# A change to a kernel

A Trainium2 kernel in raw Bass. Each change is traced through the code before it is run; then its result is given, and at the end why.

## The inputs

From the reference program:

~~~python
kernel_name = 'mk_decoder_preln_d1_seqx_r8_756cb6'
~~~

The reference program's inputs, by name, type and shape:

~~~text
x: float32 [4, 256, 256]
ctx_1024: float32 [4, 256, 128]
L0_attn_Wq: float32 [256, 2048]
L0_attn_Wk: float32 [256, 2048]
L0_attn_Wv: float32 [256, 2048]
L0_attn_Wb: float32 [256, 16]
L0_attn_bb: float32 [16]
L0_attn_Wg: float32 [256, 2048]
L0_attn_Wo: float32 [2048, 256]
L0_attn_qconv_w: float32 [2048, 4]
L0_attn_qconv_b: float32 [2048]
L0_attn_kconv_w: float32 [2048, 4]
L0_attn_kconv_b: float32 [2048]
L0_attn_qn_w: float32 [128]
L0_attn_qn_b: float32 [128]
L0_attn_kn_w: float32 [128]
L0_attn_kn_b: float32 [128]
L0_xattn_Wq: float32 [128, 128]
L0_xattn_bq: float32 [128]
L0_xattn_Wk: float32 [128, 128]
L0_xattn_bk: float32 [128]
L0_ffn_gate_weight: float32 [16, 256]
L0_ffn_e_score_correction_bias: float32 [16]
L0_ffn_gate_w: float32 [16, 128, 256]
L0_ffn_up_w: float32 [16, 128, 256]
L0_ffn_down_w: float32 [16, 256, 128]
L0_ffn_sh_gate_w: float32 [256, 256]
L0_ffn_sh_up_w: float32 [256, 256]
L0_ffn_sh_down_w: float32 [256, 256]
~~~

## The kernel

This version passes the check below. Parts that the changes do not touch are left out, as marked.

~~~python
import math
from contextlib import ExitStack
import concourse.bass as bass
from concourse import mybir
F32 = mybir.dt.float32
F32R = mybir.dt.float32r
I32 = mybir.dt.int32
ALU = mybir.AluOpType
ACT = mybir.ActivationFunctionType
AX = mybir.AxisListType
P = 128
B, L, D = 4, 256, 256
T = B * L
TT = T // P
KT = D // P
N = 512
NCH = T // N
BPC = N // L
H = 16
G = 4
NG = H // G
NP = H // 2
PW = 2 * P
RT = TT * 16
# ... lines 25 to 27 left out
E_ROUTED, E_SHARED = 16, 2
E_ALL = E_ROUTED + E_SHARED
# ... lines 30 to 37 left out
def c_values(g, k):
    n = G * g + k if isinstance(g, int) else None
    if n is not None and n < 2:
        return 2 + 8 * n
    return g * (C_HEAD * G) + (C_HEAD * k - 2)
def c_project(g, k):
    last = isinstance(g, int) and G * g + k == H - 1
    return c_values(g, k) + (0 if last else 2)
def c_scores(g, k):
    first = isinstance(g, int) and G * g + k < 2
# ... lines 48 to 59 left out
    def __init__(self, eng, sem, body=0):
        self.eng, self.sem, self.n, self.g, self.body = eng, sem, 0, 0, body
# ... lines 62 to 73 left out
def decoder_layer(nc, x_in, ctx_in, xw_in, xb_in, wb_in, bb_in, w_in, prm_in, wv_in, wo_in,
# ... lines 75 to 78 left out
    with ctx:
        def sb(name, cols, dt=F32, parts=P):
            return ctx.enter_context(nc.sbuf_tensor(name, [parts, cols], dt))
        def sem(name):
            return ctx.enter_context(nc.semaphore(name))
# ... lines 84 to 86 left out
        xT_hi = sb("xT_hi", KT * T, F32R)
        xT_lo = sb("xT_lo", KT * T, F32R)
# ... lines 89 to 91 left out
        w_raw = sb("w_raw", 2 * 3 * D)
        w_hi = sb("w_hi", 2 * 3 * D, F32R)
        w_lo = sb("w_lo", 2 * 3 * D, F32R)
        prm = sb("prm", G * 2 * PRM)
        wv_raw = sb("wv_raw", 2 * KT * PW)
        wv_hi = sb("wv_hi", 2 * KT * PW, F32R)
        wv_lo = sb("wv_lo", 2 * KT * PW, F32R)
        wo_raw = sb("wo_raw", 2 * D)
        wo_hi = sb("wo_hi", 2 * 2 * D, F32R)
        wo_lo = sb("wo_lo", 2 * 2 * D, F32R)
# ... lines 102 to 108 left out
        gate = sb("gate", G * T)
# ... lines 110 to 112 left out
        gated_hi = sb("gated_hi", G * T, F32R)
        gated_lo = sb("gated_lo", G * T, F32R)
# ... lines 115 to 140 left out
        more, same, before, tile_start = (raw[:, i * RT:(i + 1) * RT] for i in range(4))
        top8 = raw[:, 4 * RT:4 * RT + 8 * TT]
        rw_hi, rw_lo = wv_hi[:, 0:KT * H], wv_lo[:, 0:KT * H]
        routeT = gate[0:E_ROUTED, T:2 * T]
        scoreT = gate[0:E_ROUTED, 2 * T:3 * T]
# ... lines 146 to 154 stand in the diff
        p_acc = bank[2:6]
        mix_acc = bank[6:8] + bank[4:6]
        energy = (bank[0], bank[1], bank[0], bank[6])
# ... lines 158 to 161 left out
        ld_w = [sem(f"ld_w{i}") for i in range(2)]
        ld_prm = [sem(f"ld_prm{i}") for i in range(G)]
        ld_wv = [sem(f"ld_wv{i}") for i in range(2)]
        ld_route = [sem(f"ld_route{i}") for i in range(2)]
        a_full, a_copied, gate_drained = sem("a_full"), sem("a_copied"), sem("gate_drained")
        t_full, t_drained = sem("t_full"), sem("t_drained")
        c_full, c_drained = sem("c_full"), sem("c_drained")
        w_hi_ready, w_lo_ready = sem("w_hi_ready"), sem("w_lo_ready")
        wv_hi_ready, wv_lo_ready = sem("wv_hi_ready"), sem("wv_lo_ready")
        down_hi_ready, down_lo_ready = sem("down_hi_ready"), sem("down_lo_ready")
        wo_hi_ready, wo_lo_ready = sem("wo_hi_ready"), sem("wo_lo_ready")
        gated_hi_ready, gated_lo_ready = sem("gated_hi_ready"), sem("gated_lo_ready")
        p_full, p_added = sem("p_full"), sem("p_added")
# ... lines 175 to 184 left out
        x_mix_full, x_mixed = sem("x_mix_full"), sem("x_mixed")
        b_full, b_ready, b_tok_full, b_tok_ready = (
            sem("b_full"), sem("b_ready"), sem("b_tok_full"), sem("b_tok_ready"))
        b_lo_ready, r_lo_ready = sem("b_lo_ready"), sem("r_lo_ready")
        obet_ready, dmask_ready = sem("obet_ready"), sem("dmask_ready")
# ... lines 190 to 196 stand in the diff
        y_full, y_added = sem("y_full"), sem("y_added")
        block = ctx.enter_context(nc.Block())
        @block.sync
        def _(sp):
            for c in range(NCH):
                sp.dma_start(x[:, c * T:(c + 1) * T], x_in[:, c * T:(c + 1) * T]).then_inc(ld_x[c], 16)
            sp.dma_start(xw, xw_in).then_inc(ld["ctx"], 16)
            sp.dma_start(ctxT, ctx_in).then_inc(ld["ctx"], 16)
            sp.dma_start(xb[:, :], xb_in).then_inc(ld["ctx"], 16)
            sp.dma_start(ident[:, :], ident_in).then_inc(ld["const"], 16)
            sp.dma_start(wb, wb_in).then_inc(ld["beta"], 16)
            sp.dma_start(bb, bb_in).then_inc(ld["beta"], 16)
            def load_weights(g, k):
                s = k % 2
                if not (isinstance(g, int) and G * g + k < 2):
                    sp.wait_ge(w_hi_ready, units(g, k, 1, -1))
                    sp.wait_ge(w_lo_ready, units(g, k, 1, -1))
                n = G * g + k
                sp.dma_start(w_raw[:, s * 3 * D:(s + 1) * 3 * D],
                             w_in[bass.ds(n, 1), :, :].rearrange("a p c -> (a p) c")).then_inc(ld_w[s], 16)
            def load_params(g, k):
                s = k % G
                if not (isinstance(g, int) and G * g + k < G):
                    sp.wait_ge(t_drained, units(g, k - G + 1, 8))
# ... lines 221 to 223 left out
            def load_obet(g, k):
                if not (isinstance(g, int) and G * g + k < 1):
                    sp.wait_ge(decay_ready, units(g, k, 1))
# ... lines 227 to 232 left out
            def load_projection(pair):
                if not (isinstance(pair, int) and pair == 0):
                    sp.wait_ge(wo_lo_ready, pair)
# ... lines 236 to 243 left out
            sp.dma_start(tie[:, :], tie_in).then_inc(ld["tie"], 16)
            sp.wait_ge(obet_ready, 2)
            sp.dma_start(obet_rows, obetT).then_inc(ld["obet_rows"], 16)
            sp.wait_ge(ld["obet_rows"], 16)
            load_obet(0, 0)
            def step(g, k):
                n = G * g + k if isinstance(g, int) else None
                if n is None or n + 2 < H:
                    load_params(g, k + 2)
                if k % 2 == 0:
                    if n is None or n + 2 < H:
                        if n != 0:
                            sp.wait_ge(wv_lo_ready, g * 2 + k // 2)
                        load_values(g * 2 + (k // 2 + 1), (k // 2 + 1) % 2)
                    load_projection(g * 2 + k // 2)
                load_weights(g, k + 3)
                if n is None or n + 1 < H:
                    load_obet(g, k + 1)
            step(0, 0)
            step(0, 1)
            for g in range(NG - 1):
                for k in (2, 3):
                    step(g, k)
                for k in (0, 1):
                    step(g + 1, k)
            for k in (2, 3):
                step(NG - 1, k)
            def load_expert(n, s):
# ... lines 272 to 298 stand in the diff
            sp.wait_ge(ld["out"], 16 * (TT // 2))
        @block.gpsimd
        def _(pool):
            def split_low(g, k):
                s = k % 2
                pool.wait_ge(w_hi_ready, units(g, k, 1, 1))
                if not (isinstance(g, int) and G * g + k < 2):
                    pool.wait_ge(a_full, units(g, k - 1, 6))
                w = slice(s * 3 * D, (s + 1) * 3 * D)
                nc.gpsimd.tensor_tensor(w_lo[:, w], w_raw[:, w], w_hi[:, w].bitcast(F32),
                                        ALU.subtract).then_inc(w_lo_ready, 1)
            def low_values(pair, s):
                w = slice(s * N, (s + 1) * N)
                pool.wait_ge(wv_hi_ready, pair + 1)
                nc.gpsimd.tensor_tensor(wv_lo[:, w], wv_raw[:, w], wv_hi[:, w].bitcast(F32),
                                        ALU.subtract).then_inc(wv_lo_ready, 1)
# ... lines 315 to 320 left out
            def gated_low(g, k, c):
                cc = slice(k % G * T + c * N, k % G * T + (c + 1) * N)
                pool.wait_ge(gated_hi_ready, units(g, k, NCH, c + 1))
                nc.gpsimd.tensor_tensor(gated_lo[:, cc], gated[:, c * N:(c + 1) * N], gated_hi[:, cc].bitcast(F32),
                                        ALU.subtract).then_inc(gated_lo_ready, 1)
            def low_projection(pair, s):
                w = slice(s * 2 * D, (s + 1) * 2 * D)
                pool.wait_ge(wo_hi_ready, pair + 1)
                nc.gpsimd.tensor_tensor(wo_lo[:, w], wo_raw[:, :], wo_hi[:, w].bitcast(F32),
                                        ALU.subtract).then_inc(wo_lo_ready, 1)
# ... lines 331 to 343 left out
            def step(g, k):
                pool.wait_ge(rstd_ready, units(g, k, 1, 1))
                if has(g, k - 1):
                    gated_low(*head(g, k - 1), 0)
                if has(g, k + 1):
                    last_tap(*head(g, k + 1), (1,))
                    last_tap(*head(g, k + 1), (2,))
                low_shared(g, k)
                if has(g, k + 1):
                    last_tap(*head(g, k + 1), (3,))
                if has(g, k - 1):
                    gated_low(*head(g, k - 1), 1)
                if has(g, k + 2):
                    last_tap(*head(g, k + 2), (0,))
                if has(g, k + 1):
                    split_low(*head(g, k + 3))
            step(0, 0)
            step(0, 1)
            for g in range(NG - 1):
                for k in (2, 3):
                    step(g, k)
                for k in (0, 1):
                    step(g + 1, k)
            for k in (2, 3):
                step(NG - 1, k)
            def gate_up_low(n, s):
                w = slice(s * 3 * D, s * 3 * D + 2 * D)
                pool.wait_ge(w_hi_ready, n + H)
                nc.gpsimd.tensor_tensor(w_lo[:, w], w_raw[:, w], w_hi[:, w].bitcast(F32),
# ... lines 373 to 410 stand in the diff
                act.wait_ge(ln_rstd, NCH * i + c + 1)
                for t in (G * c, G * c + 1):
                    nc.scalar.activation(x_norm[:, t * D:(t + 1) * D], x[:, t * D:(t + 1) * D],
                                         ACT.Identity, scale=rstd[:, t:t + 1],
                                         bias=nmr[:, t:t + 1]).then_inc(ln_norm_act, 1)
            def half_out(i, c, dst):
                for kt in range(KT):
                    act.wait_ge(ln_full, (NCH * i + c) * KT + kt + 1)
                    nc.scalar.activation(dst[:, kt * T + c * N:kt * T + (c + 1) * N],
                                         bank[2 * c + kt][:, :], ACT.Copy).then_inc(ln_out, 1)
# ... lines 421 to 425 left out
            nc.scalar.activation(wb_hi, wb, ACT.Copy).then_inc(small_split, 1)
            def high(g, k):
                s = k % 2
                w = slice(s * 3 * D, (s + 1) * 3 * D)
                act.wait_ge(ld_w[s], uses(g, k, 2) * 16)
                if not (isinstance(g, int) and G * g + k < 2):
                    act.wait_ge(a_full, units(g, k - 1, 6))
                nc.scalar.activation(w_hi[:, w], w_raw[:, w], ACT.Copy).then_inc(w_hi_ready, 1)
            def high_values(g, k):
# ... lines 435 to 437 left out
                if not (isinstance(g, int) and G * g + k < 2):
                    act.wait_ge(c_full, c_values(g, k - 2) + 2)
                nc.scalar.activation(wv_hi[:, w], wv_raw[:, w], ACT.Copy).then_inc(wv_hi_ready, 1)
# ... lines 441 to 453 left out
            def gates(g, k, some):
                if isinstance(g, int) and G * g + k == 1:
                    act.wait_ge(ld["obet_rows"], 16)
                for c in some:
                    act.wait_ge(a_full, units(g, k, 6, 4 + c + 1))
                    if not (isinstance(g, int) and G * g + k < G - 1):
                        act.wait_ge(c_full, c_scores(g, k - G + 1) + B)
                    nc.scalar.activation(gate[:, (k % G) * T + c * N:(k % G) * T + (c + 1) * N],
                                         a_ring[c % 2][:, :], ACT.Silu).then_inc(gate_drained, 1)
            def silu(g, k, some):
                for u in some:
                    act.wait_ge(conv_done, units(g, k, 4, u + 1))
                    c = conv_of[k % 2][:, u * N:(u + 1) * N]
                    nc.scalar.activation(c, c, ACT.Silu).then_inc(silu_done, 1)
# ... lines 468 to 478 left out
            def affine(g, k, some):
                for u in some:
                    o = (k % G) * 2 * PRM + (u // NCH) * PRM + TAPS + 1
                    act.wait_ge(t_full, units(g, k, 8, 4 + u + 1))
                    if not (isinstance(g, int) and G * g + k < 1):
                        act.wait_ge(c_full, c_scores(g, k - 1) + B)
                    nc.scalar.activation(qk[:, u * N:(u + 1) * N], t_ring[u][:, :], ACT.Identity,
                                         scale=prm[:, o:o + 1], bias=prm[:, o + 1:o + 2]).then_inc(t_drained, 1)
            def gated_high(g, k, c):
                cc = slice(k % G * T + c * N, k % G * T + (c + 1) * N)
                act.wait_ge(c_drained, c_outputs(g, k) + (c + 1))
                nc.scalar.activation(gated_hi[:, cc], gated[:, c * N:(c + 1) * N],
                                     ACT.Copy).then_inc(gated_hi_ready, 1)
            def high_projection(pair, s):
                w = slice(s * 2 * D, (s + 1) * 2 * D)
                act.wait_ge(ld["wo"], pair * 16 + 16)
                nc.scalar.activation(wo_hi[:, w], wo_raw[:, :], ACT.Copy).then_inc(wo_hi_ready, 1)
            high(0, 0)
            act.wait_ge(ld_wv[0], 16)
            nc.scalar.activation(wv_hi[:, 0:N], wv_raw[:, 0:N], ACT.Copy).then_inc(wv_hi_ready, 1)
# ... lines 499 to 533 left out
            def context_att(half):
                for i, u in enumerate(att_units[2 * half:2 * half + 2], 2 * half):
                    act.wait_ge(x_attT_full, i + 1)
                    nc.scalar.activation(attT[:, u * N:(u + 1) * N], bank[i % 2][:, :],
                                         ACT.Copy).then_inc(x_attT_ready, 1)
# ... lines 539 to 542 left out
            def step(g, k):
                shared_high(g, k)
                normalise(g, k, (0,))
                normalise(g, k, (1,))
                normalise(g, k, (2,))
                normalise(g, k, (3,))
                affine(g, k, (0,))
                if has(g, k + 1):
                    gates(*head(g, k + 1), (0,))
                affine(g, k, (1,))
                if has(g, k + 1):
                    silu(*head(g, k + 1), (1,))
                    gates(*head(g, k + 1), (1,))
                affine(g, k, (2,))
                affine(g, k, (3,))
                if has(g, k + 1):
                    silu(*head(g, k + 1), (2,))
                    silu(*head(g, k + 1), (3,))
                if has(g, k + 2):
                    first_taps(*head(g, k + 2), (0,))
                if has(g, k - 1):
                    gated_high(*head(g, k - 1), 1)
                if has(g, k + 2):
                    first_taps(*head(g, k + 2), (1,))
                if has(g, k + 1):
                    high(*head(g, k + 3))
                if has(g, k + 2):
                    silu(*head(g, k + 2), (0,))
                    first_taps(*head(g, k + 2), (2,))
                    first_taps(*head(g, k + 2), (3,))
                if has(g, k + 1):
                    gated_high(g, k, 0)
            step(0, 0)
            step(0, 1)
            for g in range(NG - 1):
                for k in (2, 3):
                    step(g, k)
                for k in (0, 1):
                    step(g + 1, k)
            step(NG - 1, 2)
            g, k = NG - 1, 3
            shared_high(g, k)
            normalise(g, k, range(2 * NCH))
# ... lines 586 to 615 stand in the diff
            context_exp((4, 5))
            context_att(0)
            half_norm(1, 0)
# ... lines 619 to 660 stand in the diff
            def norm_factors(tiles, width, first=0):
                st = stats[:, 6 * first:6 * (first + tiles)].rearrange("p (t s) -> p s t", s=6)
                me, m2e, mo, m2o = st[:, 1, :], st[:, 2, :], st[:, 4, :], st[:, 5, :]
                c = slice(first, first + tiles)
                dif = steps.did(nc.vector.tensor_tensor(s_dif[:, c], me, mo, ALU.subtract))
                nc.vector.tensor_tensor(s_var[:, c], m2e, m2o, ALU.add)
                steps.after(dif)
                a = steps.did(nc.vector.scalar_tensor_tensor(
                    out=s_t[:, c], in0=s_dif[:, c], scalar=width / 4.0, in1=s_dif[:, c],
                    op0=ALU.mult, op1=ALU.mult))
# ... lines 671 to 712 left out
            def half_low(i, c):
                for kt in range(KT):
                    cc = slice(kt * T + c * N, kt * T + (c + 1) * N)
                    dve.wait_ge(ln_out, (NCH * i + c) * KT + kt + 1)
                    nc.vector.tensor_tensor(xT_lo[:, cc], bank[2 * c + kt][:, :], xT_hi[:, cc].bitcast(F32),
                                            ALU.subtract).then_inc(ln_split, 1)
# ... lines 719 to 737 left out
            nc.vector.tensor_tensor(wb_lo, wb, wb_hi.bitcast(F32), ALU.subtract).then_inc(b_lo_ready, 1)
# ... lines 739 to 832 left out
            def step(g, k):
                head_factors(g, k)
                if has(g, k - 1):
                    gated_out(*head(g, k - 1), 1)
                if has(g, k + 1):
                    scale_unit(g, k, 0)
                    taps(*head(g, k + 1), 2)
                    taps(*head(g, k + 1), 3)
                    scale_unit(g, k, 1)
                head_decay(g, k)
                if has(g, k - 2):
                    add_unit(g, k, 0)
                if has(g, k + 1):
                    head_stats(*head(g, k + 1), (0,))
                if has(g, k - 2):
                    add_unit(g, k, 1)
                if has(g, k + 1):
                    head_stats(*head(g, k + 1), (1,))
                decayed(g, k, (0,))
                decayed(g, k, (1,))
                if has(g, k + 1):
                    head_stats(*head(g, k + 1), (2,))
                decayed(g, k, (2,))
                if has(g, k + 2):
                    taps(*head(g, k + 2), 0)
                decayed(g, k, (3,))
                if has(g, k + 1):
                    head_stats(*head(g, k + 1), (3,))
                if has(g, k + 2):
                    taps(*head(g, k + 2), 1)
                gated_out(g, k, 0)
# ... lines 864 to 899 left out
            add_half(1, p_full, p_acc, p_added)
# ... lines 901 to 903 left out
            nc.vector.tensor_tensor(rw_lo, rw, rw_hi.bitcast(F32), ALU.subtract).then_inc(r_lo_ready, 1)
            add_half(0, x_mix_full, mix_acc, x_mixed)
            norm_half(2, 0)
            add_half(1, x_mix_full, mix_acc, x_mixed)
# ... lines 908 to 927 stand in the diff
            def spread(ap, n):
                return ap.unsqueeze(2).broadcast_to([P, TT, n])
            def op(*instructions):
# ... lines 931 to 937 stand in the diff
            op(nc.vector.tensor_tensor(by_tile(choice), by_tile(score),
                                       rb.unsqueeze(1).broadcast_to([P, TT, E_ROUTED]), ALU.add))
# ... lines 940 to 956 left out
               nc.vector.tensor_tensor(s4, other, own, ALU.is_equal))
            op(nc.vector.tensor_tensor(s4, s4, lower, ALU.mult))
# ... lines 959 to 972 stand in the diff
            op(ins)
            least = spread(by_tile(top8)[:, :, TOP_K - 1], E_ROUTED)
            op(nc.vector.tensor_tensor(by_tile(more), by_tile(masked), least, ALU.is_gt),
               nc.vector.tensor_tensor(by_tile(same), by_tile(masked), least, ALU.is_equal))
# ... lines 977 to 988 stand in the diff
            op(nc.vector.tensor_scalar(dn, dn, 1e-20, None, ALU.add))
            op(nc.vector.reciprocal(dn, dn))
# ... lines 991 to 1000 stand in the diff
                nc.vector.tensor_tensor(xs, y_acc[u][:, :], xs, ALU.add).then_inc(y_added, 1)
        @block.tensor
        def _(pe):
            def mm(o, l, r, start, stop):
                return nc.tensor.matmul(o, l, r, start=start, stop=stop)
            def mm3(o, l_hi, l_lo, r_hi, r_lo, start, stop, loose=False):
                nc.tensor.matmul(o, l_hi, r_lo, start=start, stop=False, skip_group_check=loose)
                nc.tensor.matmul(o, l_lo, r_hi, start=False, stop=False, skip_group_check=loose)
                return nc.tensor.matmul(o, l_hi, r_hi, start=False, stop=stop, skip_group_check=loose)
# ... lines 1010 to 1030 left out
            def energies(b):
# ... lines 1032 to 1035 left out
                else:
                    pe.wait_ge(c_drained, c_outputs(NG - 1, G - 1) + 1)
# ... lines 1038 to 1070 left out
            def xs_(t_, kt, a, b):
                return t_[:, kt * T + a:kt * T + b]
            def values_of(at, s, units, split, first=0):
                pe.wait_ge(wv_lo_ready, split)
                for i, u in enumerate(units, first):
# ... lines 1076 to 1084 left out
                    ins.then_inc(c_full, 1)
# ... lines 1086 to 1153 left out
            def project_last(h, u):
# ... lines 1155 to 1161 left out
                for j in range(2):
# ... lines 1163 to 1165 left out
                    if h == 0:
                        mm3(o, gated_hi[:, gt], gated_lo[:, gt], wo_hi[:, w], wo_lo[:, w], j == 0, False,
                            loose=True)
# ... lines 1169 to 1190 left out
            def step(g, k):
                if has(g, k + 1):
                    values_unit(g, k, 0)
                    values_unit(g, k, 1)
                to_features(g, k, (0,))
                if has(g, k - 2):
                    project_out(g, k, (0,))
                to_features(g, k, (1,))
                if has(g, k + 1):
                    project_in(*head(g, k + 1), 2, (0,))
                if has(g, k - 2):
                    project_out(g, k, (1,))
                to_features(g, k, (2,))
                if has(g, k + 1):
                    project_in(*head(g, k + 1), 2, (1,))
                to_features(g, k, (3,))
                if has(g, k + 1):
                    to_tokens(*head(g, k + 1), (0,))
                if has(g, k + 2):
                    project_in(*head(g, k + 2), 0, (0,))
                if has(g, k + 1):
                    to_tokens(*head(g, k + 1), (1,))
                scores(g, k, (0,))
                scores(g, k, (1,))
                if has(g, k + 1):
                    to_tokens(*head(g, k + 1), (2,))
                scores(g, k, (2,))
                if has(g, k + 2):
                    project_in(*head(g, k + 2), 0, (1,))
                scores(g, k, (3,))
                if has(g, k + 1):
                    to_tokens(*head(g, k + 1), (3,))
                outputs(g, k, (0,))
                if has(g, k + 2):
                    project_in(*head(g, k + 2), 1, (0,))
                    project_in(*head(g, k + 2), 1, (1,))
                outputs(g, k, (1,))
# ... lines 1228 to 1274 left out
            def router_logits(c):
                pe.wait_ge(r_lo_ready, 1)
                for kt in range(KT):
                    w = slice(kt * H, (kt + 1) * H)
                    ins = mm3(bank[4 + c][0:E_ROUTED, :], rw_hi[:, w], rw_lo[:, w],
# ... lines 1280 to 1347 stand in the diff
    from concourse.bass_utils import run_bass_kernel_spmd
    a = {k: np.asarray(v) for k, v in inputs.items()}
    def tiles(w):
# ... lines 1351 to 1364 left out
    def up(w):
# ... lines 1366 to 1394 left out
~~~

## The check

Each version is built for the chip and then run in the instruction-level simulator with its race detector on. The run must end, and the outputs must be finite and agree with the reference within bounds. A version can fail by a data race, a semaphore race, a deadlock, NaN or inf, wrong values, a read of memory that it has not written, or a refusal by the build. The simulator fills memory that was never written with NaN and refuses most reads of bytes that still belong to an earlier tile.

## Change 1, to the kernel above

~~~diff
--- before.py
+++ after.py
@@ -146,9 +146,18 @@
         wbc = tap0[:, :]
         silu_g = tok
         prod = conv
-        act_w = gate
-        act_hi, act_lo = gated_hi[:, 0:T], gated_lo[:, 0:T]
+        act_hi, act_lo = gated_hi[:, 0:2 * T], gated_lo[:, 0:2 * T]
         wb_hi, wb_lo = act_hi[:, 0:KT * H], act_lo[:, 0:KT * H]
+        def two(n, c):
+            return slice(n % 2 * T + c * N, n % 2 * T + (c + 1) * N)
+        def weighted(n, c):
+            if n <= E_SHARED:
+                return prod[:, two(n, c)]
+            o = n % 2 * 3 * T + c * N
+            return gate[:, o:o + N]
+        def early(n):
+            return (wv_hi[:, 64:64 + 3 * D], wv_lo[:, 64:64 + 3 * D]) if n == 3 else (
+                wo_hi[:, 0:3 * D], wo_lo[:, 0:3 * D])
         bank = [ctx.enter_context(nc.psum_tensor(f"bank{i}", [P, N], F32)) for i in range(8)]
         a_ring, t_ring, c_ring = bank[0:2], bank[2:6], bank[6:8]
         e_ring, y_acc = bank[0:4], bank[4:8]
@@ -190,7 +199,6 @@
         r_full, r_score = sem("r_full"), sem("r_score")
         r_tok_full, r_tok_ready = sem("r_tok_full"), sem("r_tok_ready")
         r_ready, r_tr_full, r_tr_ready = sem("r_ready"), sem("r_tr_full"), sem("r_tr_ready")
-        ones_ready = sem("ones_ready")
         e_full, g_silu, u_prod = sem("e_full"), sem("g_silu"), sem("u_prod")
         e_weighted, e_hi, e_lo = sem("e_weighted"), sem("e_hi"), sem("e_lo")
         e_down = sem("e_down")
@@ -272,27 +280,31 @@
                 m = n + (H - 1)
                 sp.dma_start(w_raw[:, s * 3 * D:(s + 1) * 3 * D],
                              w_in[bass.ds(m, 1), :, :].rearrange("a p c -> (a p) c")).then_inc(ld_w[s], 16)
-            def expert_split(n):
-                sp.wait_ge(down_lo_ready, n - E_SHARED)
             sp.wait_ge(decay_ready, H)
             sp.dma_start(rw, rw_in).then_inc(ld["router"], 16)
             sp.dma_start(rb, rb_in.broadcast_to([P, E_ROUTED])).then_inc(ld["router"], 16)
             sp.wait_ge(w_lo_ready, H + 2)
             load_expert(4, 1)
+            for n in (5, 6):
+                sp.wait_ge(w_lo_ready, n - 2 + H)
+                load_expert(n, 1 - n % 2)
             sp.wait_ge(r_tr_ready, NCH)
             sp.dma_start(route_rows, routeT).then_inc(ld["route_rows"], 16)
             sp.wait_ge(ld["route_rows"], 16)
-            def load_route(e, s, before):
-                sp.wait_ge(e_weighted, before)
+            def load_route(e, s):
+                if not (isinstance(e, int) and e < 2):
+                    sp.wait_ge(e_weighted, e * NCH - NCH)
                 sp.dma_start(wbc[:, s * T:(s + 1) * T],
                              route_rows[bass.ds(e, 1), :].broadcast_to([P, T])).then_inc(ld_route[s], 16)
             for s in range(2):
-                load_route(s, s, NCH * (s + 1))
-            with sp.Fori(0, E_ROUTED // 2 - 1) as r:
+                load_route(s, s)
+            with sp.Fori(0, E_ROUTED // 2 - 2) as r:
                 for s in range(2):
-                    expert_split(r * 2 + (3 + s))
-                    load_expert(r * 2 + (5 + s), s)
-                    load_route(r * 2 + (2 + s), s, r * (2 * NCH) + NCH * (3 + s))
+                    load_route(r * 2 + (2 + s), s)
+                    sp.wait_ge(down_lo_ready, r * 2 + (s + 1))
+                    load_expert(r * 2 + (7 + s), s)
+            for s in range(2):
+                load_route(E_ROUTED - 2 + s, s)
             for u in range(TT // 2):
                 sp.wait_ge(y_added, u + 1)
                 sp.dma_start(out[:, u * N:(u + 1) * N], x[:, u * N:(u + 1) * N]).then_inc(ld["out"], 16)
@@ -373,38 +385,46 @@
                                         ALU.subtract).then_inc(w_lo_ready, 1)
             def down_low(n, s):
                 w = slice(s * 3 * D + 2 * D, (s + 1) * 3 * D)
-                pool.wait_ge(down_hi_ready, n - E_SHARED)
+                pool.wait_ge(down_hi_ready, n - 4)
                 nc.gpsimd.tensor_tensor(w_lo[:, w], w_raw[:, w], w_hi[:, w].bitcast(F32),
                                         ALU.subtract).then_inc(down_lo_ready, 1)
-            def weigh(n, s, first):
-                for c in range(NCH):
-                    pool.wait_ge(u_prod, (n - 1) * NCH + c + 1)
-                    if not first:
-                        pool.wait_ge(e_hi, (n - 2) * NCH + c + 1)
-                        pool.wait_ge(e_lo, (n - 2) * NCH + c + 1)
-                    cc = slice(c * N, (c + 1) * N)
-                    nc.gpsimd.tensor_tensor(act_w[:, cc], prod[:, cc], wbc[:, s * T + c * N:s * T + (c + 1) * N],
-                                            ALU.mult).then_inc(e_weighted, 1)
-            pool.wait_ge(p_added, TT // 2)
-            nc.gpsimd.memset(wbc, 1.0).then_inc(ones_ready, 1)
-            pool.wait_ge(ones_ready, 1)
-            weigh(1, 0, True)
-            gate_up_low(3, 0)
-            weigh(2, 1, False)
-            gate_up_low(4, 1)
-            down_low(3, 0)
-            def step(n, s, left=2):
-                pool.wait_ge(ld_route[s], (n - 1 - s) * 8)
-                weigh(n, s, False)
-                if left > 1:
-                    gate_up_low(n + 2, s)
-                if left > 0:
-                    down_low(n + 1, 1 - s)
-            with pool.Fori(0, E_ROUTED // 2 - 1) as r:
+            def early_low(n):
+                hi, lo = early(n)
+                s = 1 - n % 2
+                pool.wait_ge(w_hi_ready, n + H)
+                nc.gpsimd.tensor_tensor(lo, w_raw[:, s * 3 * D:(s + 1) * 3 * D], hi.bitcast(F32),
+                                        ALU.subtract).then_inc(w_lo_ready, 1)
+            def weigh(n, m, s, c):
+                pool.wait_ge(u_prod, n * NCH + (c + 1 - NCH))
+                if not (isinstance(n, int) and n < 5):
+                    pool.wait_ge(e_hi, n * NCH + (c + 1 - 3 * NCH))
+                    pool.wait_ge(e_lo, n * NCH + (c + 1 - 3 * NCH))
+                nc.gpsimd.tensor_tensor(weighted(m, c), prod[:, two(m, c)],
+                                        wbc[:, s * T + c * N:s * T + (c + 1) * N],
+                                        ALU.mult).then_inc(e_weighted, 1)
+            pool.wait_ge(x_mixed, 1)
+            early_low(3)
+            early_low(4)
+            pool.wait_ge(r_ready, 1)
+            gate_up_low(5, 0)
+            gate_up_low(6, 1)
+            def step(n, m, s, up=True, down=True):
+                pool.wait_ge(ld_route[s], n * 8 - (1 + s) * 8)
+                weigh(n, m, s, 0)
+                if up:
+                    gate_up_low(n + 1, 1 - s)
+                weigh(n, m, s, 1)
+                if down:
+                    down_low(n, s)
+            step(3, 3, 0, False, False)
+            step(4, 4, 1, False, False)
+            step(5, 5, 0, False)
+            step(6, 6, 1)
+            with pool.Fori(0, E_ROUTED // 2 - 3) as r:
                 for s in range(2):
-                    step(r * 2 + (3 + s), s)
-            step(E_ALL - 1, 0, 1)
-            step(E_ALL, 1, 0)
+                    step(r * 2 + (7 + s), 7 + s, s)
+            step(E_ALL - 1, E_ALL - 1, 0)
+            step(E_ALL, E_ALL, 1, False)
         @block.scalar
         def _(act):
             def half_norm(i, c):
@@ -586,30 +606,41 @@
             affine(g, k, range(2 * NCH))
             gated_high(g, k - 1, 1)
             context_exp(range(G))
+            def early_high(n):
+                hi, _ = early(n)
+                s = 1 - n % 2
+                act.wait_ge(ld_w[s], n * 8 + (8 * (H - 1 - s) + 16))
+                if n == 3:
+                    act.wait_ge(c_full, c_values(NG - 1, 2) + 2)
+                else:
+                    act.wait_ge(p_full, TT // 2)
+                nc.scalar.activation(hi, w_raw[:, s * 3 * D:(s + 1) * 3 * D], ACT.Copy).then_inc(w_hi_ready, 1)
             def gate_up_high(n, s):
                 act.wait_ge(ld_w[s], n * 8 + (8 * (H - 1 - s) + 16))
-                act.wait_ge(e_full, n * 4 - 8)
+                if isinstance(n, int) and n < 7:
+                    act.wait_ge(e_full, (n - 4) * 4)
+                else:
+                    act.wait_ge(e_full, n * 4 - 8)
                 w = slice(s * 3 * D, s * 3 * D + 2 * D)
                 nc.scalar.activation(w_hi[:, w], w_raw[:, w], ACT.Copy).then_inc(w_hi_ready, 1)
             def down_high(n, s):
-                act.wait_ge(ld_w[s], n * 8 + (8 * (H - 1 - s) + 16))
                 act.wait_ge(e_down, n - 2)
                 w = slice(s * 3 * D + 2 * D, (s + 1) * 3 * D)
                 nc.scalar.activation(w_hi[:, w], w_raw[:, w], ACT.Copy).then_inc(down_hi_ready, 1)
-            def gate_silu(n, first, chunks=range(NCH)):
+            def gate_silu(n, m, chunks=range(NCH)):
                 for c in chunks:
-                    act.wait_ge(e_full, (n - 1) * 4 + 2 * c + 1)
-                    if not first:
-                        act.wait_ge(u_prod, (n - 2) * NCH + c + 1)
-                    cc = slice(c * N, (c + 1) * N)
-                    nc.scalar.activation(silu_g[:, cc], e_ring[2 * c][:, :], ACT.Silu).then_inc(g_silu, 1)
-            def act_high(n, first):
-                for c in range(NCH):
-                    act.wait_ge(e_weighted, (n - 1) * NCH + c + 1)
-                    if not first:
-                        act.wait_ge(e_down, n - 1)
-                    cc = slice(c * N, (c + 1) * N)
-                    nc.scalar.activation(act_hi[:, cc], act_w[:, cc], ACT.Copy).then_inc(e_hi, 1)
+                    act.wait_ge(e_full, n * 4 + (2 * c - 3))
+                    if not (isinstance(n, int) and n < 3):
+                        act.wait_ge(u_prod, n * NCH + (c + 1 - 3 * NCH))
+                    nc.scalar.activation(silu_g[:, two(m, c)], e_ring[2 * c][:, :], ACT.Silu).then_inc(g_silu, 1)
+            def act_high(n, m, chunks=range(NCH)):
+                for c in chunks:
+                    if m <= E_SHARED:
+                        act.wait_ge(u_prod, (n - 1) * NCH + c + 1)
+                    else:
+                        act.wait_ge(e_weighted, n * NCH + (c + 1 - 3 * NCH))
+                        act.wait_ge(e_down, n - 2)
+                    nc.scalar.activation(act_hi[:, two(m, c)], weighted(m, c), ACT.Copy).then_inc(e_hi, 1)
             act.wait_ge(ld["router"], 32)
             nc.scalar.activation(rw_hi, rw, ACT.Copy).then_inc(small_split, 1)
             context_soft(0)
@@ -619,42 +650,54 @@
             context_exp((6, 7))
             half_out(1, 0, xT)
             context_soft(1)
+            early_high(3)
+            early_high(4)
             context_att(1)
             half_norm(1, 1)
             half_out(1, 1, xT)
             for c in range(NCH):
                 half_norm(2, c)
                 half_out(2, c, xT_hi)
-            for c in range(NCH):
+            def router_scores(c):
                 act.wait_ge(r_full, c + 1)
                 nc.scalar.activation(scoreT[:, c * N:(c + 1) * N], bank[4 + c][0:E_ROUTED, :],
                                      ACT.Sigmoid).then_inc(r_score, 1)
-            gate_silu(1, True, (0,))
+            router_scores(0)
+            gate_silu(1, 1, (0,))
+            router_scores(1)
             act.wait_ge(r_tok_full, 1)
             nc.scalar.activation(score, bank[4][:, 0:TT * E_ROUTED], ACT.Copy).then_inc(r_tok_ready, 1)
-            gate_silu(1, True, (1,))
-            gate_up_high(3, 0)
-            act_high(1, True)
-            gate_silu(2, False)
-            gate_up_high(4, 1)
-            act_high(2, False)
-            down_high(3, 0)
+            gate_silu(1, 1, (1,))
+            act_high(1, 1, (0,))
+            gate_silu(2, 2, (0,))
+            act_high(1, 1, (1,))
+            gate_silu(2, 2, (1,))
+            act_high(2, 2)
+            gate_silu(3, 3)
+            gate_up_high(5, 0)
+            gate_up_high(6, 1)
             for c in range(NCH):
                 act.wait_ge(r_tr_full, c + 1)
                 nc.scalar.activation(routeT[:, c * N:(c + 1) * N], e_ring[2 + c][0:E_ROUTED, :],
                                      ACT.Copy).then_inc(r_tr_ready, 1)
-            def step(n, s, left=2):
-                gate_silu(n, False)
-                if left > 1:
-                    gate_up_high(n + 2, s)
-                act_high(n, False)
-                if left > 0:
-                    down_high(n + 1, 1 - s)
-            with act.Fori(0, E_ROUTED // 2 - 1) as r:
+            def step(n, m, s, up=True):
+                gate_silu(n, m)
+                if up:
+                    gate_up_high(n + 1, 1 - s)
+                act_high(n, m)
+                down_high(n, s)
+            gate_silu(4, 4)
+            act_high(3, 3)
+            gate_silu(5, 5)
+            act_high(4, 4)
+            act_high(5, 5)
+            down_high(5, 0)
+            step(6, 6, 1)
+            with act.Fori(0, E_ROUTED // 2 - 3) as r:
                 for s in range(2):
-                    step(r * 2 + (3 + s), s)
-            step(E_ALL - 1, 0, 1)
-            step(E_ALL, 1, 0)
+                    step(r * 2 + (7 + s), 7 + s, s)
+            step(E_ALL - 1, E_ALL - 1, 0)
+            step(E_ALL, E_ALL, 1, False)
         @block.vector
         def _(dve):
             steps = Steps(dve, dve_step, body=G * 15)
@@ -908,20 +951,22 @@
             half_low(2, 0)
             norm_half(2, 1)
             half_low(2, 1)
-            def u_times(n, first=False, chunks=range(NCH)):
+            def u_times(n, m, chunks=range(NCH)):
                 for c in chunks:
-                    dve.wait_ge(e_full, (n - 1) * 4 + 2 * c + 2)
-                    dve.wait_ge(g_silu, (n - 1) * NCH + c + 1)
-                    if not first:
-                        dve.wait_ge(e_weighted, (n - 2) * NCH + c + 1)
-                    cc = slice(c * N, (c + 1) * N)
-                    nc.vector.tensor_tensor(prod[:, cc], e_ring[2 * c + 1][:, :], silu_g[:, cc],
+                    dve.wait_ge(e_full, n * 4 + (2 * c - 2))
+                    dve.wait_ge(g_silu, n * NCH + (c + 1 - NCH))
+                    if not (isinstance(n, int) and n < 5):
+                        dve.wait_ge(e_weighted, n * NCH + (c + 1 - 5 * NCH))
+                    elif n > E_SHARED:
+                        dve.wait_ge(e_hi, (n - 3) * NCH + c + 1)
+                        dve.wait_ge(e_lo, (n - 3) * NCH + c + 1)
+                    nc.vector.tensor_tensor(prod[:, two(m, c)], e_ring[2 * c + 1][:, :], silu_g[:, two(m, c)],
                                             ALU.mult).then_inc(u_prod, 1)
-            def act_low(n):
-                for c in range(NCH):
-                    dve.wait_ge(e_hi, (n - 1) * NCH + c + 1)
-                    cc = slice(c * N, (c + 1) * N)
-                    nc.vector.tensor_tensor(act_lo[:, cc], act_w[:, cc], act_hi[:, cc].bitcast(F32),
+            def act_low(n, m, chunks=range(NCH)):
+                for c in chunks:
+                    dve.wait_ge(e_hi, n * NCH + (c + 1 - NCH))
+                    nc.vector.tensor_tensor(act_lo[:, two(m, c)], weighted(m, c),
+                                            act_hi[:, two(m, c)].bitcast(F32),
                                             ALU.subtract).then_inc(e_lo, 1)
             def by_tile(ap):
                 return ap.rearrange("p (t e) -> p t e", t=TT)
@@ -931,7 +976,7 @@
                 steps.after(steps.did(instructions[-1]))
             op(nc.vector.memset(tile_start, 1.0))
             nc.vector.memset(by_tile(tile_start)[:, :, 0:1], 0.0)
-            u_times(1, True, (0,))
+            u_times(1, 1, (0,))
             dve.wait_ge(r_tok_ready, 1)
             dve.wait_ge(ld["router"], 32)
             dve.wait_ge(ld["tie"], 16)
@@ -959,14 +1004,14 @@
             op(nc.vector.tensor_tensor(m4, m4, s4, ALU.add))
             op(nc.vector.tensor_reduce(by_tile(gmask), m4, op=ALU.add, axis=AX.X))
             op(nc.vector.tensor_scalar(gmask, gmask, TOPK_GROUP - 0.5, None, ALU.is_lt))
-            u_times(1, True, (1,))
+            u_times(1, 1, (1,))
             gm4 = gmask.unsqueeze(2).broadcast_to([P, TT * EG, EPG])
             k4 = masked.rearrange("p (q e) -> p q e", e=EPG)
             op(nc.vector.tensor_tensor(k4, choice.rearrange("p (q e) -> p q e", e=EPG), gm4, ALU.mult))
             op(nc.vector.tensor_scalar(gmask, gmask, -VERY_NEGATIVE, VERY_NEGATIVE, ALU.mult, ALU.add))
             op(nc.vector.tensor_tensor(k4, k4, gm4, ALU.add))
-            act_low(1)
-            u_times(2, chunks=(0,))
+            u_times(2, 2, (0,))
+            act_low(1, 1)
             for t in range(TT):
                 ins = nc.vector.max(out=top8[:, t * 8:(t + 1) * 8],
                                     in_=masked[:, t * E_ROUTED:(t + 1) * E_ROUTED])
@@ -977,12 +1022,12 @@
             above = gpair[:, 0:TT]
             op(nc.vector.tensor_reduce(above, by_tile(more), op=ALU.add, axis=AX.X),
                nc.vector.tensor_tensor_scan(before, tile_start, same, 0.0, ALU.mult, ALU.add))
-            u_times(2, chunks=(1,))
+            u_times(2, 2, (1,))
             op(nc.vector.tensor_tensor(by_tile(before), by_tile(before), spread(above, E_ROUTED), ALU.add))
             op(nc.vector.tensor_scalar(before, before, TOP_K + 0.5, None, ALU.is_lt))
             op(nc.vector.tensor_tensor(same, same, before, ALU.mult))
             op(nc.vector.tensor_tensor(same, same, more, ALU.add))
-            act_low(2)
+            act_low(2, 2)
             op(nc.vector.tensor_tensor(weight, same, score, ALU.mult))
             dn = denom[:, 0:TT]
             op(nc.vector.tensor_reduce(dn, by_tile(weight), op=ALU.add, axis=AX.X))
@@ -991,10 +1036,18 @@
             op(nc.vector.tensor_scalar(dn, dn, ROUTED_SCALE, None, ALU.mult))
             nc.vector.tensor_tensor(by_tile(weight), by_tile(weight), spread(dn, E_ROUTED),
                                     ALU.mult).then_inc(r_ready, 1)
-            with dve.Fori(0, E_ROUTED // 2) as r:
+            u_times(3, 3)
+            u_times(4, 4)
+            act_low(3, 3)
+            u_times(5, 5)
+            act_low(4, 4)
+            act_low(5, 5)
+            u_times(6, 6)
+            act_low(6, 6)
+            with dve.Fori(0, E_ROUTED // 2 - 2) as r:
                 for s in range(2):
-                    u_times(r * 2 + (3 + s))
-                    act_low(r * 2 + (3 + s))
+                    u_times(r * 2 + (7 + s), 7 + s)
+                    act_low(r * 2 + (7 + s), 7 + s)
             for u in range(TT // 2):
                 dve.wait_ge(y_full, u + 1)
                 xs = x[:, u * N:(u + 1) * N]
@@ -1280,68 +1333,79 @@
                               xs_(xT_hi, kt, c * N, (c + 1) * N), xs_(xT_lo, kt, c * N, (c + 1) * N),
                               kt == 0, kt == KT - 1)
                 ins.then_inc(r_full, 1)
-            def gate_up(n, s, first=False, chunks=range(NCH)):
+            def gate_up(n, s, parts=((0, 0), (0, 1), (1, 0), (1, 1))):
                 pe.wait_ge(w_lo_ready, n + H)
+                hi, lo = w_hi[:, s * 3 * D:(s + 1) * 3 * D], w_lo[:, s * 3 * D:(s + 1) * 3 * D]
+                if isinstance(n, int) and n in (3, 4):
+                    hi, lo = early(n)
+                for c, j in parts:
+                    if not (isinstance(n, int) and n == 1):
+                        pe.wait_ge(g_silu if j == 0 else u_prod, n * NCH + (c + 1 - 2 * NCH))
+                    for kt in range(KT):
+                        o = j * D + kt * P
+                        ins = mm3(e_ring[2 * c + j][:, :], hi[:, o:o + P], lo[:, o:o + P],
+                                  xs_(xT_hi, kt, c * N, (c + 1) * N), xs_(xT_lo, kt, c * N, (c + 1) * N),
+                                  kt == 0, kt == KT - 1)
+                    ins.then_inc(e_full, 1)
+            def down(n, m, s, chunks=range(NCH)):
+                hi, lo = w_hi[:, s * 3 * D:(s + 1) * 3 * D], w_lo[:, s * 3 * D:(s + 1) * 3 * D]
+                if m in (3, 4):
+                    hi, lo = early(m)
+                elif m > 4:
+                    pe.wait_ge(down_lo_ready, n - 4)
+                o = 2 * D
                 for c in chunks:
-                    for j in range(2):
-                        if not first:
-                            pe.wait_ge(g_silu if j == 0 else u_prod, (n - 2) * NCH + c + 1)
-                        for kt in range(KT):
-                            o = s * 3 * D + j * D + kt * P
-                            ins = mm3(e_ring[2 * c + j][:, :], w_hi[:, o:o + P], w_lo[:, o:o + P],
-                                      xs_(xT_hi, kt, c * N, (c + 1) * N), xs_(xT_lo, kt, c * N, (c + 1) * N),
-                                      kt == 0, kt == KT - 1)
-                        ins.then_inc(e_full, 1)
-            def down(n, s, first, last):
-                if not (isinstance(n, int) and n <= E_SHARED):
-                    pe.wait_ge(down_lo_ready, n - E_SHARED)
-                o = s * 3 * D + 2 * D
-                for t in range(TT):
-                    if t % G == 0:
-                        pe.wait_ge(e_lo, (n - 1) * NCH + t // G + 1)
-                    tt = slice(t * P, (t + 1) * P)
-                    ins = mm3(y_acc[t // 2][:, (t % 2) * D:(t % 2 + 1) * D], act_hi[:, tt], act_lo[:, tt],
-                              w_hi[:, o:o + D], w_lo[:, o:o + D], first and t % 2 == 0, last, loose=True)
-                    if last and t % 2:
-                        ins.then_inc(y_full, 1)
-                if not last:
-                    ins.then_inc(e_down, 1)
+                    pe.wait_ge(e_lo, n * NCH + (c + 1 - NCH))
+                    for t in range(G * c, G * (c + 1)):
+                        tt = slice(m % 2 * T + t * P, m % 2 * T + (t + 1) * P)
+                        ins = mm3(y_acc[t // 2][:, (t % 2) * D:(t % 2 + 1) * D], act_hi[:, tt], act_lo[:, tt],
+                                  hi[:, o:o + D], lo[:, o:o + D], m == 1 and t % 2 == 0, m == E_ALL, loose=True)
+                        if m == E_ALL and t % 2:
+                            ins.then_inc(y_full, 1)
+                    if m < E_ALL and c == NCH - 1:
+                        ins.then_inc(e_down, 1)
             half_transpose(2, 0)
             pe.wait_ge(ln_split, KT * NCH + KT)
             router_logits(0)
-            gate_up(1, 0, True, (0,))
+            gate_up(1, 0, ((0, 0),))
             half_transpose(2, 1)
+            gate_up(1, 0, ((0, 1),))
             pe.wait_ge(ln_split, 2 * KT * NCH)
             router_logits(1)
-            gate_up(1, 0, True, (1,))
+            gate_up(1, 0, ((1, 0),))
             pe.wait_ge(r_score, NCH)
             for t in range(TT):
                 ins = nc.tensor.transpose(bank[4][:, t * E_ROUTED:(t + 1) * E_ROUTED],
                                           scoreT[:, t * P:(t + 1) * P], ident[0:E_ROUTED, 0:E_ROUTED])
             ins.then_inc(r_tok_full, 1)
+            gate_up(1, 0, ((1, 1),))
             gate_up(2, 1)
             pe.wait_ge(r_tok_ready, 1)
-            down(1, 0, True, False)
-            gate_up(3, 0, chunks=(0,))
-            down(2, 1, False, False)
+            down(1, 1, 0)
+            gate_up(3, 0)
+            down(2, 2, 1, (0,))
             pe.wait_ge(r_ready, 1)
-            pe.wait_ge(g_silu, 2 * NCH)
-            pe.wait_ge(u_prod, 2 * NCH)
+            pe.wait_ge(g_silu, 3 * NCH)
+            pe.wait_ge(u_prod, 3 * NCH)
             for c in range(NCH):
                 for j in range(G):
                     t = c * G + j
                     ins = nc.tensor.transpose(e_ring[2 + c][0:E_ROUTED, j * P:(j + 1) * P],
                                               weight[:, t * E_ROUTED:(t + 1) * E_ROUTED], ident[:, :])
                 ins.then_inc(r_tr_full, 1)
+            down(2, 2, 1, (1,))
             pe.wait_ge(r_tr_ready, NCH)
-            gate_up(3, 0, chunks=(1,))
             gate_up(4, 1)
-            down(3, 0, False, False)
-            with pe.Fori(0, E_ROUTED // 2 - 1) as r:
+            gate_up(5, 0)
+            down(3, 3, 0)
+            gate_up(6, 1)
+            down(4, 4, 1)
+            with pe.Fori(0, E_ROUTED // 2 - 2) as r:
                 for s in range(2):
-                    gate_up(r * 2 + (5 + s), s)
-                    down(r * 2 + (4 + s), 1 - s, False, False)
-            down(E_ALL, 1, False, True)
+                    gate_up(r * 2 + (7 + s), s)
+                    down(r * 2 + (5 + s), 5 + s, s)
+            down(E_ALL - 1, E_ALL - 1, 0)
+            down(E_ALL, E_ALL, 1)
 def kernel(**inputs):
     import numpy as np
     import concourse.bacc as bacc
~~~

### Trace

1. Hunks in order.
   - Aliases: `act_w` goes. `act_hi`/`act_lo` widen to 2T of `gated_hi`/`gated_lo`. `two`, `weighted` (in `gate`) and `early` (in `wv_*`/`wo_*`) are new.
   - Semaphores: `ones_ready` goes.
   - Sync: loads of experts 5 and 6 come early; the route and expert loop has new counts.
   - Pool: the memset is gone; `early_low`, `weigh` and `step` are new.
   - Scalar: `early_high`, `gate_up_high`, `down_high`, `gate_silu` and `act_high` are new or renumbered, in a new order.
   - Vector: `u_times` and `act_low` use two slots, with a new order and loop.
   - Tensor: `gate_up` takes parts, `down` takes chunks, and the order is new.

2. Extents. `weighted` uses columns 0:T for even n and 3T:4T for odd n of `gate` (4T). `routeT` is at T:2T and `scoreT` at 2T:3T, so all are disjoint. `early(3)` is columns 64:832 of 1024, past `rw_hi` at 0:32. `early(4)` is 0:768 of 1024. `gated_hi` has 4T. The widths of `tok` and `conv` are in omitted lines, though the four N-wide conv units match 2T.

3. Does an early split read the right `w_raw`? Index n+15 makes expert 3 index 18, slot 0, the tenth load: `n * 8 + (8 * (H - 1 - s) + 16)` = 24+120+16 = 160. Expert 4 in slot 1 gives 32+112+16 = 160, also the tenth. Expert 5 overwrites slot 0 after `w_lo_ready` 19, which is expert 3's low split, itself after its high split. Expert 6 waits for 20. Expert 5's wait value is 176, the eleventh load. These agree.

4. Can early weights overwrite live attention weights? For n=3, Scalar waits for `c_values(NG - 1, 2) + 2`, the value units of step 14, the last step for which `has(g, k + 1)` holds. For n=4 it waits for `p_full` 4. Pool writes the low halves after `w_hi_ready` 19 and 20, so it inherits both waits. The increments of `p_full` are in omitted lines; `add_half(1, p_full, p_acc, p_added)` and the old wait `p_added, TT // 2` fit four units in total.

5. Removing the memset removes an ordering on `wbc`. Do old tap accesses race with `load_route(0, 0)`? Sync waits for `r_tr_ready` 2. That follows Scalar's taps in its queue, PE's transposes after `r_ready`, and Vector's taps. Pool's last taps feed Scalar's `silu`. The Trainium skill's ScalarE/VectorE strict FIFO queues support this chain. Shared experts no longer read `wbc`: `weighted` returns `prod` for n<=2. No unwritten read arises.

6. Prologue on PE. Expert 1's (0,0) writes bank 0 after `ln_split` 6. (0,1) writes bank 1 under the same wait. (1,0) and (1,1) write banks 2 and 3 after `ln_split` 8. `e_full` runs 1,2,3,4. Scalar's waits are 1 and 3, Vector's 2 and 4. Scalar reaches `router_scores(0)` after `half_out(2, 1)`, whose transpose on PE needs neither score nor silu. Bank 4 is transposed after `r_score` 2 and copied before `down(1)`.

7. Experts 1 and 2. PE's expert 2 waits for `g_silu` 1, `u_prod` 1, `g_silu` 2, `u_prod` 2. Vector runs `u_times(2, c0)` with `e_full` 6 and `g_silu` 3; Scalar supplies 3 before `act_high(1, c1)`. Vector's `act_low(1)` waits for `e_hi` 1 and 2, which need `u_prod` 1 and 2, both already posted. PE `down(1)` waits for `e_lo` 1,2. No cycle forms.

8. Routing transpose. PE runs `gate_up(3)` with `g_silu` 3,4 and `u_prod` 3,4, then `down(2, c0)` with `e_lo` 3. It waits for `r_ready`, `g_silu` 6 and `u_prod` 6. Scalar posts 5 and 6 in `gate_silu(3, 3)` (`e_full` 9, 11). Vector posts 5 and 6 right after `r_ready`, its slot guarded by `e_hi` and `e_lo` 1,2. Banks 2 and 3 are then free of readers. `down(2, c1)` uses banks 6 and 7 while Scalar reads 2 and 3. `r_tr_ready` 2 guards `gate_up(4)`. `gate_up_high(5)` and `(6)` sit before the copies: they need `e_full` 4 and 8 and loads gated by `w_lo_ready` 19 and 20, while Pool's early splits precede its `r_ready` wait. That is not circular.

9. Experts 3 to 6. Pool `weigh(3)` waits for `ld_route[0]` 16 and `u_prod` 5,6, and posts `e_weighted` 1,2. Scalar's `act_high(3)` waits for 1,2 and `e_down` 1, so expert 1's slot is free. Vector `u_times(4)` waits for `e_hi`/`e_lo` 3,4; `u_times(5)` waits for `e_weighted` 1,2, the sole reader of expert 3's `prod`. `act_high(5)` waits for `e_down` 3. PE reaches `down(3)` after `gate_up(5)`, which needs `g_silu` 7,8 and `u_prod` 7,8; these come from `gate_silu(4)` and `u_times(4)` without `act_high(5)`. Then `down_high(5)` posts 1, `down_low(5)` posts 1, and expert 7 loads.

10. The loops' first trip, n=7. `gate_silu` waits for `e_full` 25,27 and `u_prod` 9,10 (expert 5, same slot). `weigh` waits for `ld_route[0]` 56-8=48, `u_prod` 13,14, and `e_hi`/`e_lo` 9,10. `act_high` waits for `e_weighted` 9,10 and `e_down` 5. `gate_up_high(8, 1)` waits for `ld_w[1]` 192, the twelfth load, and `e_full` 24. That load waits for `down_lo_ready` 2, posted at the end of Pool's step 6. Pool's low split of expert 8 falls between its chunks and needs only that Scalar split. PE does `gate_up(7)` before `down(5)`, which feeds `act_high(7)`. No edge points forward in a circle.

11. Was the removed `ld_w` wait in `down_high` needed? `gate_up_high(n)` is earlier on Scalar with the same value. The down columns wait for `e_down` n-2. For n=5 and 6 the old readers are experts 1 and 2, covered by 3 and 4. `down_lo_ready, n - 4` matches postings that begin with expert 5.

12. Tails. Sync routes are 0,1, then 2..13, then 14,15; experts load 7..18. Pool and Scalar loops cover 7..16, then 17 and 18, with up-splits ending at 18. Vector covers 7..18. PE does `gate_up` 7..18 and `down` 5..16, then 17 and 18. Route e waits for `e_weighted` 2e-2: e=15 needs 28, expert 16 finished, the previous user of slot 1. The final `y_full` reaches 4. Each of these semaphores keeps one incrementing source with matching waits.

13. The riskiest access is the early weight write into `wo_hi` during attention's tail, closed by `act.wait_ge(p_full, TT // 2)`. The widened `tok` and `conv` slots rest on omitted widths. Every printed count agrees, so the forecast is a pass.

Verdict before the run: it passes the check (chance of passing: 83 in 100).

### Result

The version passed the check. It also gave the right result on a Trainium2 chip.

## Why change 1 passed

A near version deadlocked:

~~~text
DeadlockException: Deadlock detected!
simulate(): machine quiescent with 7 timeline(s) still parked — deadlock:
  Core 0: PL waits for SP, SP waits for PL.
  The program has branches, so an instruction said to be still to come may never run.
  Core 0: PL is stuck at I-596 (EventSemaphore, just before kernel.py:402): ld_route0 (Sem120) is 16 and must be >= 32. SP I-247 (DMACopy, kernel.py:297) would add 16, but comes 4 instructions after I-7851, where SP is stuck; 1 more instruction would add to it.
[cut]
~~~

From that version to this one:

~~~diff
--- before.py
+++ after.py
@@ -301,7 +301,7 @@
             with sp.Fori(0, E_ROUTED // 2 - 2) as r:
                 for s in range(2):
+                    load_route(r * 2 + (2 + s), s)
                     sp.wait_ge(down_lo_ready, r * 2 + (s + 1))
                     load_expert(r * 2 + (7 + s), s)
-                    load_route(r * 2 + (2 + s), s)
             for s in range(2):
                 load_route(E_ROUTED - 2 + s, s)
~~~

The riskiest place is the new order on Sync's queue, where one wait can hold back loads that Pool needs first. Route 2 serves expert 5. Pool's `step(5, 5, 0, False)` first waits for `ld_route[0]` at 5·8−8 = 32, weighs, and only then posts the first `down_lo_ready` in `down_low`.

In the loop's first trip the passing Sync issues `load_route(r * 2 + (2 + s), s)` before `sp.wait_ge(down_lo_ready, r * 2 + (s + 1))`. That route load waits only for `e_weighted` 2, posted when expert 3 is weighed, so it brings `ld_route[0]` to 32. Pool then posts `down_lo_ready` 1 and expert 7 loads. The same order holds on every trip: route 2r+2+s serves expert 2r+5+s, whose down split gives 2r+s+1.

The near version put the route load after that wait. Its message shows `ld_route0` at 16, needing 32, with the adding DMACopy 4 instructions behind I-7851, where SP is stuck. The message does not print SP's semaphore; the code and "SP waits for PL" make it very likely `down_lo_ready` >= 1.

The deciding rule comes from the code: a wait placed ahead of a load on one queue must not need work that itself waits for that load. The simulator and chip passes are for the shipped order; the near order on a chip is not run.

The trace in hindsight. Steps 9, 10 and 12 carry the forecast, and their printed counts recount correctly: 16 for expert 3's route, 48 for expert 7's, 28 for route 15. The gap is that step 9 goes from the `down_low(5)` post to expert 7's load without setting expert 5's route load against Sync's `down_lo_ready` wait, and step 12 counts routes without that order, which is the near version's failure. Steps 2, 4 and 5 lean on left-out lines: the widths of `tok` and `conv`, the increments of `p_full`, and the tap chain over `wbc`. The passing run settles these for the simulator, and the chip gave the right result.

To carry over. When a change reorders prefetches on one issuing queue, take each wait there and check that the instruction satisfying it does not itself depend on a load queued behind the wait, especially in the loop's first trip.
